# A change to a kernel

A Trainium2 kernel in Tile. Each change is traced through the code before it is run; then its result is given, and at the end why.

## The inputs

The reference program's inputs, by name, type and shape:

~~~text
x: float32 [4, 16, 16, 1024]
L0_conv_Wq: float32 [1024, 1024]
L0_conv_Wk: float32 [1024, 256]
L0_conv_Wv: float32 [1024, 256]
L0_conv_q_gamma: float32 [1024]
L0_conv_q_beta: float32 [1024]
L0_conv_q_mean: float32 [1024]
L0_conv_q_var: float32 [1024]
L0_conv_v_gamma: float32 [256]
L0_conv_v_beta: float32 [256]
L0_conv_v_mean: float32 [256]
L0_conv_v_var: float32 [256]
L0_conv_rel_pos_emb: float32 [31, 31, 256, 1]
L1_attn_W_attn: float32 [3072, 1024]
L1_attn_b_attn: float32 [3072]
L1_attn_W_proj: float32 [1024, 1024]
L1_attn_b_proj: float32 [1024]
L1_ffn_gate_w: float32 [1024, 8]
L1_ffn_gate_b: float32 [8]
L1_ffn_expert_w: float32 [8, 1024, 1024]
L1_ffn_expert_b: float32 [8, 1024]
~~~

## The kernel

This version passes the check below.

~~~python
from contextlib import ExitStack
import concourse.bass as bass
import concourse.tile as tile
from concourse import mybir
from concourse.bass import ts
from concourse.masks import make_causal_mask, make_identity, make_upper_triangular
from concourse._compat import with_exitstack
F32 = mybir.dt.float32
I32 = mybir.dt.int32
AF = mybir.ActivationFunctionType
ALU = mybir.AluOpType
AX = mybir.AxisListType
PSUM = bass.MemoryType.PSUM
P = 128
C = 1024
NC = C // P
B = 4
M = 256
TOK = B * M
NT = TOK // P
HEADS0 = 4
BH = B * HEADS0
SIDE = 16
REL = 2 * SIDE - 1
GROUP = 32
H = 16
D = C // H
NPAIR = H // 2
E = 8
HALF = 512
BN_EPS = 0.001
EPS = 1e-5
NEG = -1e29
THRESHOLD = 0.1
SLOTS = 5 * P
@with_exitstack
def kernel_body(
    ctx: ExitStack,
    tc: tile.TileContext,
    x: bass.AP,
    xT: bass.AP,
    Wq: bass.AP,
    Wk: bass.AP,
    Wv: bass.AP,
    q_gamma: bass.AP,
    q_beta: bass.AP,
    q_mean: bass.AP,
    q_var: bass.AP,
    v_gamma: bass.AP,
    v_beta: bass.AP,
    v_mean: bass.AP,
    v_var: bass.AP,
    embT: bass.AP,
    W_attnT: bass.AP,
    b_qk: bass.AP,
    b_v: bass.AP,
    W_projT: bass.AP,
    b_proj: bass.AP,
    gate_w: bass.AP,
    gate_b: bass.AP,
    expert_w: bass.AP,
    expert_b: bass.AP,
    out: bass.AP,
):
    nc = tc.nc
    const = ctx.enter_context(tc.tile_pool(name="const", bufs=1))
    xpool = ctx.enter_context(tc.tile_pool(name="xpool", bufs=1))
    big = ctx.enter_context(tc.tile_pool(name="big", bufs=2))
    wpool = ctx.enter_context(tc.tile_pool(name="wpool", bufs=2))
    small = ctx.enter_context(tc.tile_pool(name="small", bufs=4))
    ps = ctx.enter_context(tc.tile_pool(name="ps", bufs=3, space=PSUM))
    def big_tile(name):
        return big.tile([P, NC, TOK], F32, tag="big", name=name)
    def w_tile(name, *parts, pool=None):
        w = (pool or wpool).tile([P, NC, HALF], F32, tag="w", name=name)
        at = 0
        for part in parts:
            n = part.shape[1]
            nc.sync.dma_start(w[:, :, at : at + n], part.rearrange("(c p) n -> p c n", p=P))
            at += n
        return w
    def mm(name):
        return ps.tile([P, HALF], F32, tag="mm", name=name)
    def tr(name):
        return ps.tile([P, HALF], F32, tag="tr", name=name)
    def inverse_root(dst, var, eps):
        nc.vector.tensor_scalar(dst, var, eps, None, ALU.add)
        nc.scalar.activation(dst, dst, AF.Sqrt)
        nc.vector.reciprocal(dst, dst)
    ident = const.tile([P, P], F32, tag="ident", name="ident")
    make_identity(nc, ident)
    xs = [xpool.tile([P, C], F32, tag=f"x{t}", name=f"x{t}") for t in range(NT)]
    with ExitStack() as layer0:
        l0 = layer0.enter_context(tc.tile_pool(name="l0", bufs=1))
        xn = big_tile("xn")
        for c in range(NC):
            nc.sync.dma_start(xn[:, c, :], xT[ts(c, P), :])
        w_kv = w_tile("w_kv", Wk, Wv)
        vp = l0.tile([P, 4, 2], F32, tag="vp", name="vp")
        for i, a in enumerate((v_gamma, v_beta, v_mean, v_var)):
            nc.gpsimd.dma_start(vp[:, i, :], a)
        emb = l0.tile([P, 2, REL, REL], F32, tag="emb", name="emb")
        nc.gpsimd.dma_start(emb.rearrange("p c i j -> p c (i j)"), embT)
        for t in range(NT):
            nc.scalar.dma_start(xs[t], x[ts(t, P), :])
        v_T = l0.tile([P, 2, TOK], F32, tag="v_T", name="v_T")
        lc = l0.tile([P, B, 2, M], F32, tag="lc", name="lc")
        q0 = big.tile([P, 2, SIDE, SIDE, BH], F32, tag="big", name="q0")
        with tc.tile_pool(name="proj", bufs=1) as proj, tc.tile_pool(name="projw", bufs=2) as projw:
            average = proj.tile([P, P], F32, tag="average", name="average")
            nc.vector.memset(average, 0.0)
            for g in range(P // GROUP):
                nc.vector.memset(average[ts(g, GROUP), ts(g, GROUP)], 1.0 / GROUP)
            for c in range(NC):
                stats = small.tile([P, B, 6], F32, tag="gn_stats", name=f"gn_stats{c}")
                mv = small.tile([P, B, 2], F32, tag="gn_mv", name=f"gn_mv{c}")
                for b in range(B):
                    nc.vector.bn_stats(stats[:, b, :], xn[:, c, ts(b, M)])
                    nc.vector.bn_aggr(mv[:, b, :], stats[:, b, :])
                pm = tr(f"gn_pm{c}")
                nc.tensor.matmul(pm[:, :B], average, mv[:, :, 0], start=True, stop=True)
                mean = small.tile([P, B], F32, tag="gn_mean", name=f"gn_mean{c}")
                nc.vector.tensor_copy(mean, pm[:, :B])
                spread = small.tile([P, B], F32, tag="gn_spread", name=f"gn_spread{c}")
                nc.vector.tensor_sub(spread, mv[:, :, 0], mean)
                nc.vector.tensor_mul(spread, spread, spread)
                nc.vector.tensor_add(spread, spread, mv[:, :, 1])
                pv = tr(f"gn_pv{c}")
                nc.tensor.matmul(pv[:, :B], average, spread, start=True, stop=True)
                rstd = small.tile([P, B], F32, tag="gn_rstd", name=f"gn_rstd{c}")
                inverse_root(rstd, pv[:, :B], EPS)
                for b in range(B):
                    nc.vector.tensor_scalar(
                        xn[:, c, ts(b, M)],
                        xn[:, c, ts(b, M)],
                        mean[:, b : b + 1],
                        rstd[:, b : b + 1],
                        ALU.subtract,
                        ALU.mult,
                    )
            inverse_root(vp[:, 3, :], vp[:, 3, :], BN_EPS)
            nc.vector.tensor_mul(vp[:, 0, :], vp[:, 0, :], vp[:, 3, :])
            nc.vector.tensor_mul(vp[:, 2, :], vp[:, 2, :], vp[:, 0, :])
            nc.vector.tensor_sub(vp[:, 1, :], vp[:, 1, :], vp[:, 2, :])
            q_scale = proj.tile([P, C], F32, tag="q_scale", name="q_scale")
            q_shift = proj.tile([P, C], F32, tag="q_shift", name="q_shift")
            with tc.tile_pool(name="bn", bufs=1) as bn:
                mean = bn.tile([P, C], F32, tag="q_mean", name="q_mean_sb")
                var = bn.tile([P, C], F32, tag="q_var", name="q_var_sb")
                for t, a in ((q_scale, q_gamma), (q_shift, q_beta), (mean, q_mean), (var, q_var)):
                    nc.gpsimd.dma_start(t, a.partition_broadcast(P))
                inverse_root(var, var, BN_EPS)
                nc.vector.tensor_mul(q_scale, q_scale, var)
                nc.vector.tensor_mul(mean, mean, q_scale)
                nc.vector.tensor_sub(q_shift, q_shift, mean)
            k_T = proj.tile([P, 2, B, 4, 64], F32, tag="k_T", name="k_T")
            for t in range(NT):
                pk = mm(f"pk{t}")
                for c in range(NC):
                    nc.tensor.matmul(
                        pk[:, :M], xn[:, c, ts(t, P)], w_kv[:, c, :M], start=(c == 0), stop=(c == NC - 1)
                    )
                top = small.tile([P, 1], F32, tag="k_top", name=f"k_top{t}")
                nc.vector.tensor_reduce(top, pk[:, :M], AX.X, ALU.max, negate=True)
                k_e = projw.tile([P, M], F32, tag="k_e", name=f"k_e{t}")
                total = small.tile([P, 1], F32, tag="k_total", name=f"k_total{t}")
                nc.scalar.activation(k_e, pk[:, :M], AF.Exp, bias=top, accum_out=total)
                nc.vector.reciprocal(total, total)
                nc.vector.tensor_scalar(k_e, k_e, total, None, ALU.mult)
                pt = tr(f"pkt{t}")
                for j in range(2):
                    nc.tensor.transpose(pt[:, ts(j, P)], k_e[:, ts(j, P)], ident)
                nc.vector.tensor_copy(
                    k_T[:, :, t // 2, :, ts(t % 2, 32)],
                    pt[:, : 2 * P].rearrange("p (j d k) -> p j k d", j=2, k=4),
                )
            for j in range(2):
                for th in range(2):
                    pv = mm(f"pv{j}_{th}")
                    for c in range(NC):
                        nc.tensor.matmul(
                            pv,
                            w_kv[:, c, M + j * P : M + (j + 1) * P],
                            xn[:, c, ts(th, HALF)],
                            start=(c == 0),
                            stop=(c == NC - 1),
                        )
                    nc.scalar.activation(
                        v_T[:, j, ts(th, HALF)],
                        pv,
                        AF.Identity,
                        bias=vp[:, 1, j : j + 1],
                        scale=vp[:, 0, j : j + 1],
                    )
            for kc in range(2):
                w_q = w_tile(f"w_q{kc}", Wq[:, ts(kc, HALF)])
                for t in range(NT):
                    pq = mm(f"pq{kc}_{t}")
                    for c in range(NC):
                        nc.tensor.matmul(
                            pq, xn[:, c, ts(t, P)], w_q[:, c, :], start=(c == 0), stop=(c == NC - 1)
                        )
                    q_s = projw.tile([P, HALF], F32, tag="q_s", name=f"q_s{kc}_{t}")
                    nc.vector.tensor_mul(q_s, pq, q_scale[:, ts(kc, HALF)])
                    for hl in range(2):
                        rows = slice(hl * 64, hl * 64 + 64)
                        for kl in range(2):
                            nc.vector.tensor_add(
                                q0[kl * 64 : kl * 64 + 64, kc, :, :, 2 * t + hl].rearrange("p i j -> p (i j)"),
                                q_s[rows, ts(kl, M)],
                                q_shift[rows, kc * HALF + kl * M : kc * HALF + (kl + 1) * M],
                            )
            for b in range(B):
                pl = mm(f"pl{b}")
                for kc in range(2):
                    for j in range(2):
                        nc.tensor.matmul(
                            pl[:, ts(kc, M)],
                            k_T[:, j, b, 2 * kc : 2 * kc + 2, :].rearrange("p k d -> p (k d)"),
                            v_T[:, j, ts(b, M)],
                            start=(j == 0),
                            stop=(j == 1),
                        )
                nc.scalar.copy(lc[:, b, :, :].rearrange("p k v -> p (k v)"), pl)
        S2 = SIDE // 2
        s0 = big.tile([P, 2, SIDE, SIDE, BH], F32, tag="big", name="s0")
        tpool = layer0.enter_context(tc.tile_pool(name="tpool", bufs=2))
        for R, first, n_i in ((1, 0, 16), (2, 0, 15), (0, 8, 8), (3, 0, 7)):
            rows = min(S2, REL - S2 * R)
            parts = rows * SIDE
            group = 2 if n_i > S2 else 4
            T = tpool.tile([P, n_i, SIDE, BH], F32, tag="T", name=f"T{R}", padded_shape=[P, SIDE, SIDE, BH])
            for n0 in range(0, SIDE, group):
                pT = mm(f"pT{R}_{n0}")
                out_T = pT[:parts, : group * BH * n_i].rearrange("p (j i h) -> p j i h", j=group, h=BH)
                for g in range(group):
                    nj = n0 + g
                    at = SIDE - 1 - nj
                    window = tpool.tile([P, 2, rows, SIDE], F32, tag="window", name=f"window{R}_{nj}", bufs=4, padded_shape=[P, 2, S2, SIDE])
                    nc.gpsimd.tensor_copy(window, emb[:, :, S2 * R : S2 * R + rows, at : at + SIDE])
                    for kc in range(2):
                        nc.tensor.matmul(
                            out_T[:, g, :, :],
                            window[:, kc, :, :].rearrange("p i j -> p (i j)"),
                            q0[:, kc, first : first + n_i, nj, :],
                            start=(kc == 0),
                            stop=(kc == 1),
                        )
                evict = nc.scalar.copy if n0 // group % 2 == 0 else nc.vector.tensor_copy
                evict(T[:parts, :, n0 : n0 + group, :].rearrange("p i j h -> p j i h"), out_T)
            for i in range(n_i):
                ni = first + i
                start = S2 * R + ni - SIDE + 1
                for mh in range(2):
                    lo, hi = max(start, mh * S2), min(start + rows, mh * S2 + S2)
                    if lo < hi:
                        nc.sync.dma_start(
                            s0[(lo - mh * S2) * SIDE : (hi - mh * S2) * SIDE, mh, ni, :, :],
                            T[(lo - start) * SIDE : (hi - start) * SIDE, i, :, :],
                        )
        for t in range(NT):
            b, nt = divmod(t, 2)
            for hp in range(2):
                py = mm(f"pyc{t}_{hp}")
                for hl in range(2):
                    bh = b * HEADS0 + 2 * hp + hl
                    for kc in range(2):
                        nc.tensor.matmul(
                            py[:, ts(hl, M)],
                            q0[:, kc, ts(nt, S2), :, bh].rearrange("p i j -> p (i j)"),
                            lc[:, b, kc, :],
                            start=(kc == 0),
                            stop=(kc == 1),
                        )
                nc.vector.tensor_add(xs[t][:, ts(hp, HALF)], xs[t][:, ts(hp, HALF)], py)
        for t in range(NT):
            b, nt = divmod(t, 2)
            for hp in range(2):
                py = mm(f"pyp{t}_{hp}")
                for hl in range(2):
                    bh = b * HEADS0 + 2 * hp + hl
                    for mh in range(2):
                        nc.tensor.matmul(
                            py[:, ts(hl, M)],
                            s0[:, mh, ts(nt, S2), :, bh].rearrange("p i j -> p (i j)"),
                            v_T[:, mh, ts(b, M)],
                            start=(mh == 0),
                            stop=(mh == 1),
                        )
                nc.vector.tensor_add(xs[t][:, ts(hp, HALF)], xs[t][:, ts(hp, HALF)], py)
    def layer_norm(pool, t, dst, name):
        stats = small.tile([P, 2, 6], F32, tag="ln_stats", name=f"{name}_stats{t}")
        for j in range(2):
            nc.vector.bn_stats(stats[:, j, :], xs[t][:, ts(j, HALF)])
        mv = small.tile([P, 2], F32, tag="ln_mv", name=f"{name}_mv{t}")
        nc.vector.bn_aggr(mv, stats)
        rstd = small.tile([P, 1], F32, tag="ln_rstd", name=f"{name}_rstd{t}")
        inverse_root(rstd, mv[:, 1:2], EPS)
        ln = pool.tile([P, C], F32, tag="ln", name=f"{name}{t}")
        nc.vector.tensor_scalar(ln, xs[t], mv[:, 0:1], rstd, ALU.subtract, ALU.mult)
        for j in range(2):
            pt = tr(f"{name}_pt{t}_{j}")
            for c in range(4):
                nc.tensor.transpose(pt[:, ts(c, P)], ln[:, (4 * j + c) * P : (4 * j + c + 1) * P], ident)
            to = dst[:, 4 * j : 4 * j + 4, ts(t, P)]
            of = pt.rearrange("p (c n) -> p c n", c=4)
            if j == 0:
                nc.scalar.copy(to, of)
            else:
                nc.vector.tensor_copy(to, of)
    with ExitStack() as attention:
        wpool3 = attention.enter_context(tc.tile_pool(name="wpool3", bufs=1))
        l1 = attention.enter_context(tc.tile_pool(name="l1", bufs=1))
        mask = l1.tile([P, 3, P], F32, tag="mask", name="mask")
        nc.gpsimd.memset(mask[:, 1, :], 0.0)
        make_causal_mask(nc, mask[:, 0, :], NEG)
        make_causal_mask(nc, mask[:, 2, :], NEG)
        bqk = l1.tile([P, 2 * NPAIR], F32, tag="bqk", name="bqk")
        nc.gpsimd.dma_start(bqk, b_qk)
        bv = l1.tile([P, C], F32, tag="bv", name="bv")
        nc.gpsimd.dma_start(bv, b_v.partition_broadcast(P))
        ln1 = big_tile("ln1")
        with tc.tile_pool(name="ln1w", bufs=2) as ln1w:
            bp = ln1w.tile([P, C], F32, tag="bp", name="bp", bufs=1)
            nc.gpsimd.dma_start(bp, b_proj.partition_broadcast(P))
            for t in range(NT):
                layer_norm(ln1w, t, ln1, "ln1")
                nc.gpsimd.tensor_add(xs[t], xs[t], bp)
        l1w = attention.enter_context(tc.tile_pool(name="l1w", bufs=2))
        w_qk, w_v, qk, v1 = {}, {}, {}, {}
        def project_qk(pair, part, th):
            g = pair // 2
            if part == 0 and th == 0:
                if pair % 2 == 0:
                    w_qk[g] = w_tile(f"w_qk{g}", W_attnT[:, ts(g, M)], W_attnT[:, C + g * M : C + (g + 1) * M])
                qk[pair] = l1w.tile([P, 2, TOK], F32, tag="qk", name=f"qk{pair}")
            pq = mm(f"pqk{pair}_{part}_{th}")
            at = part * M + (pair % 2) * P
            for c in range(NC):
                nc.tensor.matmul(
                    pq, w_qk[g][:, c, at : at + P], ln1[:, c, ts(th, HALF)], start=(c == 0), stop=(c == NC - 1)
                )
            n = part * NPAIR + pair
            nc.scalar.activation(
                qk[pair][:, part, ts(th, HALF)], pq, AF.Identity, bias=bqk[:, n : n + 1]
            )
        def project_v(g, tp):
            if tp == 0:
                if g % 2 == 0:
                    w_v[g // 2] = w_tile(f"w_v{g // 2}", W_attnT[:, 2 * C + (g // 2) * HALF : 2 * C + (g // 2 + 1) * HALF], pool=wpool3)
                v1[g] = l1w.tile([P, NT, M], F32, tag="v1", name=f"v1_{g}")
            pv = mm(f"pv1_{g}_{tp}")
            for i in range(2):
                for c in range(NC):
                    nc.tensor.matmul(
                        pv[:, ts(i, M)],
                        ln1[:, c, ts(2 * tp + i, P)],
                        w_v[g // 2][:, c, ts(g % 2, M)],
                        start=(c == 0),
                        stop=(c == NC - 1),
                    )
            nc.vector.tensor_add(
                v1[g][:, 2 * tp : 2 * tp + 2, :],
                pv.rearrange("p (i n) -> p i n", i=2),
                bv[:, ts(g, M)].unsqueeze(1).to_broadcast([P, 2, M]),
            )
        def projections(pair):
            units = [lambda a=a, th=th: project_qk(pair, a, th) for a in range(2) for th in range(2)]
            if pair % 2 == 0:
                units += [lambda tp=tp: project_v(pair // 2, tp) for tp in range(4)]
            return units
        def scores(pair, b):
            psc = ps.tile([P, 2, HALF], F32, tag="sc", name=f"sc{pair}_{b}", bufs=1)
            for h in range(2):
                rows = slice(h * D, h * D + D)
                for qt in range(2):
                    nc.tensor.matmul(
                        psc[:, h, qt * P : qt * P + (qt + 1) * P],
                        qk[pair][rows, 0, b * M + qt * P : b * M + (qt + 1) * P],
                        qk[pair][rows, 1, b * M : b * M + (qt + 1) * P],
                        start=True,
                        stop=True,
                    )
            s = l1w.tile([P, 2, 3 * P], F32, tag="s", name=f"s{pair}_{b}")
            nc.vector.scalar_tensor_tensor(
                s,
                psc[:, :, : 3 * P],
                1.0 / D**0.5,
                mask.rearrange("p a b -> p (a b)").unsqueeze(1).to_broadcast([P, 2, 3 * P]),
                ALU.mult,
                ALU.add,
            )
            top = small.tile([P, 2, 2], F32, tag="top", name=f"top{pair}_{b}")
            total = small.tile([P, 2, 2], F32, tag="total", name=f"total{pair}_{b}")
            for qt in range(2):
                cols = slice(qt * P, qt * P + (qt + 1) * P)
                nc.vector.tensor_reduce(top[:, qt, :], s[:, :, cols], AX.X, ALU.max, negate=True)
                for h in range(2):
                    nc.scalar.activation(
                        s[:, h, cols],
                        s[:, h, cols],
                        AF.Exp,
                        bias=top[:, qt, h : h + 1],
                        accum_out=total[:, qt, h : h + 1],
                    )
            nc.vector.reciprocal(total, total)
            return s, total
        def values(pair, b, s, total):
            g, off = pair // 2, (pair % 2) * P
            s_T = l1w.tile([P, 2, 3 * P], F32, tag="s_T", name=f"s_T{pair}_{b}")
            for h in range(2):
                pt = tr(f"pst{pair}_{b}_{h}")
                for i in range(3):
                    nc.tensor.transpose(pt[:, ts(i, P)], s[:, h, ts(i, P)], ident)
                nc.scalar.copy(s_T[:, h, :], pt[:, : 3 * P])
            pa = mm(f"pa{pair}_{b}")
            for h in range(2):
                for i, (qt, kt) in enumerate(((0, 0), (1, 0), (1, 1))):
                    nc.tensor.matmul(
                        pa[:, qt * P + h * D : qt * P + (h + 1) * D],
                        s_T[:, h, ts(i, P)],
                        v1[g][:, 2 * b + kt, off + h * D : off + (h + 1) * D],
                        start=(kt == 0),
                        stop=(kt == qt),
                    )
            y = l1w.tile([P, 2, P], F32, tag="y", name=f"y{pair}_{b}")
            nc.vector.tensor_mul(
                y.rearrange("p q (h d) -> p (q h) d", h=2),
                pa[:, :M].rearrange("p (q d) -> p q d", d=D),
                total.rearrange("p q h -> p (q h)").unsqueeze(2).to_broadcast([P, 4, D]),
            )
            pt = tr(f"pyt{pair}_{b}")
            for qt in range(2):
                nc.tensor.transpose(pt[:, ts(qt, P)], y[:, qt, :], ident)
            nc.vector.tensor_copy(y_T[:, pair, ts(b, M)], pt[:, :M])
        y_T = big_tile("y_T")
        for unit in projections(0):
            unit()
        waiting = None
        for pair in range(NPAIR):
            ahead = projections(pair + 1) if pair + 1 < NPAIR else []
            n = len(ahead) // B
            for b in range(B):
                now = (pair, b, *scores(pair, b))
                for unit in ahead[b * n : (b + 1) * n]:
                    unit()
                if waiting is not None:
                    values(*waiting)
                waiting = now
        values(*waiting)
    dram = ctx.enter_context(tc.tile_pool(name="dram", bufs=1, space=bass.MemoryType.DRAM))
    rows = dram.tile([TOK, C + E], F32, name="rows")
    lists = [dram.tile([TOK, 1], I32, name=f"list{e}") for e in range(E)]
    with tc.tile_pool(name="l2", bufs=1) as l2, tc.tile_pool(name="l2w", bufs=2) as l2w:
        gw = l2.tile([P, NC, E], F32, tag="gw", name="gw")
        nc.gpsimd.dma_start(gw, gate_w.rearrange("(c p) e -> p c e", p=P))
        gb = l2.tile([P, E], F32, tag="gb", name="gb")
        nc.gpsimd.dma_start(gb, gate_b.partition_broadcast(P))
        eb = l2.tile([E, C], F32, tag="eb", name="eb")
        nc.gpsimd.dma_start(eb, expert_b)
        token = l2.tile([P, NT], I32, tag="token", name="token")
        nc.gpsimd.iota(token, pattern=[[P, NT]], base=0, channel_multiplier=1)
        from_end = l2.tile([P, NT], F32, tag="from_end", name="from_end")
        nc.vector.tensor_copy(from_end, token)
        nc.vector.tensor_scalar(from_end, from_end, -1.0, TOK - 1.0, ALU.mult, ALU.add)
        before = l2.tile([P, P], F32, tag="before", name="before")
        make_upper_triangular(nc, before, diag=False)
        ones = l2.tile([P, P], F32, tag="ones", name="ones")
        nc.vector.memset(ones, 1.0)
        kept = l2.tile([P, E], F32, tag="kept", name="kept")
        nc.vector.memset(kept, 0.0)
        g_T = l2.tile([E, TOK], F32, tag="g_T", name="g_T")
        w_p = [w_tile(f"w_p{j}", W_projT[:, ts(j, HALF)]) for j in range(2)]
        def expert_weights(e, name):
            w = big_tile(f"{name}{e}")
            for j in range(2):
                nc.sync.dma_start(
                    w[:, :, ts(j, HALF)], expert_w[e][:, ts(j, HALF)].rearrange("(c p) n -> p c n", p=P)
                )
            return w
        w_first = expert_weights(0, "w_e")
        def project_out(t):
            for j in range(2):
                po = mm(f"po{t}_{j}")
                for c in range(NC):
                    nc.tensor.matmul(
                        po, y_T[:, c, ts(t, P)], w_p[j][:, c, :], start=(c == 0), stop=(c == NC - 1)
                    )
                nc.vector.tensor_add(xs[t][:, ts(j, HALF)], xs[t][:, ts(j, HALF)], po)
        def route(t):
            stats = small.tile([P, 2, 6], F32, tag="ln_stats", name=f"ln2_stats{t}")
            for j in range(2):
                nc.vector.bn_stats(stats[:, j, :], xs[t][:, ts(j, HALF)])
            mv = small.tile([P, 2], F32, tag="ln_mv", name=f"ln2_mv{t}")
            nc.vector.bn_aggr(mv, stats)
            rstd = small.tile([P, 1], F32, tag="ln_rstd", name=f"ln2_rstd{t}")
            inverse_root(rstd, mv[:, 1:2], EPS)
            row = l2w.tile([P, C + E], F32, tag="row", name=f"row{t}")
            nc.vector.tensor_scalar(row[:, :C], xs[t], mv[:, 0:1], rstd, ALU.subtract, ALU.mult)
            row_T = l2w.tile([P, NC, P], F32, tag="row_T", name=f"row_T{t}")
            transpose_rows(row, row_T, f"row{t}")
            pg = tr(f"pg{t}")
            for c in range(NC):
                nc.tensor.matmul(pg[:, :E], row_T[:, c, :], gw[:, c, :], start=(c == 0), stop=(c == NC - 1))
            gates = row[:, C:]
            top = small.tile([P, 1], F32, tag="g_top", name=f"g_top{t}")
            fix = small.tile([P, 1], F32, tag="g_fix", name=f"g_fix{t}")
            keep = small.tile([P, E], F32, tag="g_keep", name=f"g_keep{t}")
            nc.vector.tensor_add(gates, pg[:, :E], gb)
            nc.vector.tensor_reduce(top, gates, AX.X, ALU.max, negate=True)
            nc.scalar.activation(gates, gates, AF.Exp, bias=top)
            nc.vector.tensor_reduce(top, gates, AX.X, ALU.add)
            nc.vector.reciprocal(top, top)
            nc.vector.tensor_scalar(gates, gates, top, None, ALU.mult)
            nc.vector.tensor_scalar(keep, gates, THRESHOLD, None, ALU.is_ge)
            nc.vector.tensor_mul(gates, gates, keep)
            nc.vector.tensor_reduce(top, gates, AX.X, ALU.add)
            nc.vector.tensor_scalar(fix, top, 0.0, None, ALU.is_equal)
            nc.vector.tensor_add(top, top, fix)
            nc.vector.reciprocal(top, top)
            nc.vector.tensor_scalar(gates, gates, top, None, ALU.mult)
            pp = tr(f"pp{t}")
            nc.tensor.matmul(pp[:, :E], before, keep, start=True, stop=False)
            nc.tensor.matmul(pp[:, :E], ones, kept, start=False, stop=True)
            nc.vector.tensor_add(kept, kept, keep)
            place = small.tile([P, E], F32, tag="place", name=f"place{t}")
            nc.vector.tensor_scalar(place, keep, -1.0, 1.0, ALU.mult, ALU.add)
            nc.vector.tensor_scalar(place, place, from_end[:, t : t + 1], None, ALU.mult)
            nc.vector.tensor_add(place, place, pp[:, :E])
            at = small.tile([P, 3, E], I32, tag="at", name=f"at{t}")
            nc.vector.tensor_copy(at[:, 0, :], place)
            nc.vector.tensor_scalar(at[:, 1, :], at[:, 0, :], P - 1, 3, ALU.bitwise_and, ALU.logical_shift_left)
            nc.vector.tensor_scalar(at[:, 2, :], at[:, 0, :], 7, None, ALU.logical_shift_right)
            nc.vector.tensor_tensor(at[:, 0, :], at[:, 1, :], at[:, 2, :], ALU.bitwise_or)
            for e in range(E):
                nc.gpsimd.indirect_dma_start(
                    out=lists[e],
                    out_offset=bass.IndirectOffsetOnAxis(ap=at[:, 0, e : e + 1], axis=0),
                    in_=token[:, t : t + 1],
                    in_offset=None,
                )
            nc.sync.dma_start(rows[ts(t, P), :], row)
            pt = tr(f"pgt{t}")
            nc.tensor.transpose(pt[:E, :P], gates, ident)
            nc.vector.tensor_copy(g_T[:, ts(t, P)], pt[:E, :P])
        def transpose_rows(row, row_T, name):
            for j in range(2):
                pt = tr(f"{name}_pt{j}")
                for c in range(4):
                    nc.tensor.transpose(pt[:, ts(c, P)], row[:, (4 * j + c) * P : (4 * j + c + 1) * P], ident)
                to = row_T[:, 4 * j : 4 * j + 4, :]
                of = pt.rearrange("p (c n) -> p c n", c=4)
                if j == 0:
                    nc.scalar.copy(to, of)
                else:
                    nc.vector.tensor_copy(to, of)
        for t in range(NT):
            project_out(t)
            if t:
                route(t - 1)
        route(NT - 1)
        pn = tr("pn")
        nc.tensor.matmul(pn[:, :E], ones, kept, start=True, stop=True)
        most = l2.tile([P, 1], F32, tag="most", name="most")
        nc.vector.tensor_reduce(most, pn[:, :E], AX.X, ALU.max)
        most_i = l2.tile([P, 1], I32, tag="most_i", name="most_i")
        nc.vector.tensor_copy(most_i, most)
        for t in range(NT):
            for j in range(2):
                acc = xs[t][:, ts(j, HALF)]
                pb = mm(f"pb{j}_{t}")
                nc.tensor.matmul(pb, g_T[:, ts(t, P)], eb[:, ts(j, HALF)], start=True, stop=True)
                nc.vector.tensor_add(acc, acc, pb)
            nc.sync.dma_start(out[ts(t, P), :], xs[t])
        indices = []
        for e in range(E):
            index = l2.tile([P, NT], I32, tag=f"index{e}", name=f"index{e}")
            nc.sync.dma_start(index, lists[e].rearrange("(p k) o -> p (k o)", p=P))
            indices.append(index)
        def experts(first, last, name):
            jobs = [(e, k) for e in range(E) for k in range(first, last)]
            def fetch(e, k):
                row = l2w.tile([P, C + E], F32, tag="xg", name=f"{name}_xg{e}_{k}", bufs=4)
                nc.gpsimd.indirect_dma_start(
                    out=row,
                    out_offset=None,
                    in_=rows,
                    in_offset=bass.IndirectOffsetOnAxis(ap=indices[e][:, k : k + 1], axis=0),
                )
                return row
            def turn(e, k, row):
                row_T = l2w.tile([P, NC, P], F32, tag="xg_T", name=f"{name}_xg_T{e}_{k}", bufs=3)
                transpose_rows(row, row_T, f"{name}_xg{e}_{k}")
                return row_T
            def multiply(e, k, w, row, row_T):
                y = l2w.tile([P, C], F32, tag="ye", name=f"{name}_ye{e}_{k}", bufs=3)
                for j in range(2):
                    pe = mm(f"{name}_pe{e}_{k}_{j}")
                    for c in range(NC):
                        nc.tensor.matmul(
                            pe, row_T[:, c, :], w[:, c, ts(j, HALF)], start=(c == 0), stop=(c == NC - 1)
                        )
                    gate = row[:, C + e : C + e + 1]
                    if j == 0:
                        nc.scalar.mul(y[:, ts(j, HALF)], pe, gate)
                    else:
                        nc.vector.tensor_scalar(y[:, ts(j, HALF)], pe, gate, None, ALU.mult)
                nc.gpsimd.indirect_dma_start(
                    out=out,
                    out_offset=bass.IndirectOffsetOnAxis(ap=indices[e][:, k : k + 1], axis=0),
                    in_=y,
                    in_offset=None,
                    compute_op=ALU.add,
                )
            w = {0: w_first} if first == 0 else {0: expert_weights(0, name)}
            ready = []
            fetched = [(*jobs[0], fetch(*jobs[0])), (*jobs[1], fetch(*jobs[1]))]
            ready = [(*fetched[0], turn(*fetched[0]))]
            for n, (e, k) in enumerate(jobs):
                if k == first and e + 1 < E:
                    w[e + 1] = expert_weights(e + 1, name)
                if n + 2 < len(jobs):
                    fetched.append((*jobs[n + 2], fetch(*jobs[n + 2])))
                if n + 1 < len(jobs):
                    ready.append((*fetched[n + 1], turn(*fetched[n + 1])))
                _, _, row, row_T = ready[n]
                multiply(e, k, w[e], row, row_T)
        experts(0, SLOTS // P, "w_e")
        count = nc.values_load(most_i[0:1, 0:1])
        with tc.If(count > SLOTS):
            experts(SLOTS // P, NT, "w_r")
def _laid_out(inputs):
    import numpy as np
    def get(name):
        return np.asarray(inputs[name])
    def columns(a):
        return a.reshape(-1, P).T
    x = get("x").reshape(TOK, C)
    w_attn, b_attn = get("L1_attn_W_attn"), get("L1_attn_b_attn")
    emb = get("L0_conv_rel_pos_emb").reshape(REL * REL, 64, 2, 2).transpose(3, 1, 2, 0)
    return {
        "x": x,
        "xT": x.T,
        "Wq": get("L0_conv_Wq"),
        "Wk": get("L0_conv_Wk"),
        "Wv": get("L0_conv_Wv"),
        "q_gamma": get("L0_conv_q_gamma"),
        "q_beta": get("L0_conv_q_beta"),
        "q_mean": get("L0_conv_q_mean"),
        "q_var": get("L0_conv_q_var"),
        "v_gamma": columns(get("L0_conv_v_gamma")),
        "v_beta": columns(get("L0_conv_v_beta")),
        "v_mean": columns(get("L0_conv_v_mean")),
        "v_var": columns(get("L0_conv_v_var")),
        "embT": emb.reshape(P, 2, REL * REL),
        "W_attnT": w_attn.T,
        "b_qk": columns(b_attn[: 2 * C]),
        "b_v": b_attn[2 * C :],
        "W_projT": get("L1_attn_W_proj").T,
        "b_proj": get("L1_attn_b_proj"),
        "gate_w": get("L1_ffn_gate_w"),
        "gate_b": get("L1_ffn_gate_b"),
        "expert_w": get("L1_ffn_expert_w"),
        "expert_b": get("L1_ffn_expert_b"),
    }
def kernel(**inputs):
    import numpy as np
    import concourse.bacc as bacc
    from concourse.bass_utils import run_bass_kernel_spmd
    nc = bacc.Bacc("TRN2", target_bir_lowering=False, num_devices=1)
    arrays, args = {}, []
    for name, a in _laid_out(inputs).items():
        a = np.ascontiguousarray(a)
        arrays[f"in_{name}_dram"] = a
        args.append(nc.dram_tensor(f"in_{name}_dram", a.shape, mybir.dt.from_np(a.dtype), kind="ExternalInput").ap())
    args.append(nc.dram_tensor("out_0_dram", (TOK, C), F32, kind="ExternalOutput").ap())
    with tile.TileContext(nc) as tc:
        kernel_body(tc, *args)
    r = run_bass_kernel_spmd(nc, [arrays], core_ids=[0])
    return r.results[0]["out_0_dram"].reshape(B, SIDE, SIDE, C)
~~~

## The check

Each version is built for the chip and then run in the instruction-level simulator with its race detector on. The run must end, and the outputs must be finite and agree with the reference within bounds. A version can fail by a data race, a semaphore race, a deadlock, NaN or inf, wrong values, a read of memory that it has not written, or a refusal by the build. The simulator fills memory that was never written with NaN and refuses most reads of bytes that still belong to an earlier tile. Tile gives a tile its slot at its first write; tiles of one tag take their slots in the order in which the code first writes them, while other ready work may be reordered; a deadlock over slots is found when the kernel is built.

## Change 1, to the kernel above

~~~diff
--- before.py
+++ after.py
@@ -456,20 +456,19 @@
         nc.gpsimd.dma_start(gw, gate_w.rearrange("(c p) e -> p c e", p=P))
         gb = l2.tile([P, E], F32, tag="gb", name="gb")
         nc.gpsimd.dma_start(gb, gate_b.partition_broadcast(P))
-        eb = l2.tile([E, C], F32, tag="eb", name="eb")
-        nc.gpsimd.dma_start(eb, expert_b)
         token = l2.tile([P, NT], I32, tag="token", name="token")
         nc.gpsimd.iota(token, pattern=[[P, NT]], base=0, channel_multiplier=1)
-        from_end = l2.tile([P, NT], F32, tag="from_end", name="from_end")
-        nc.vector.tensor_copy(from_end, token)
+        from_end = l2.tile([P, NT, E], F32, tag="from_end", name="from_end")
+        nc.vector.tensor_copy(from_end, token.unsqueeze(2).to_broadcast([P, NT, E]))
         nc.vector.tensor_scalar(from_end, from_end, -1.0, TOK - 1.0, ALU.mult, ALU.add)
+        nc.vector.tensor_scalar(from_end[:, :, 0], from_end[:, :, 0], float(P), None, ALU.subtract)
         before = l2.tile([P, P], F32, tag="before", name="before")
         make_upper_triangular(nc, before, diag=False)
         ones = l2.tile([P, P], F32, tag="ones", name="ones")
         nc.vector.memset(ones, 1.0)
         kept = l2.tile([P, E], F32, tag="kept", name="kept")
         nc.vector.memset(kept, 0.0)
-        g_T = l2.tile([E, TOK], F32, tag="g_T", name="g_T")
+        kept_short = l2.tile([P, 1], F32, tag="kept_short", name="kept_short")
         w_p = [w_tile(f"w_p{j}", W_projT[:, ts(j, HALF)]) for j in range(2)]
         def expert_weights(e, name):
             w = big_tile(f"{name}{e}")
@@ -477,17 +476,26 @@
                 nc.sync.dma_start(
                     w[:, :, ts(j, HALF)], expert_w[e][:, ts(j, HALF)].rearrange("(c p) n -> p c n", p=P)
                 )
-            return w
-        w_first = expert_weights(0, "w_e")
-        def project_out(t):
+            bias = l2w.tile([P, C], F32, tag="bias", name=f"{name}_bias{e}")
+            nc.scalar.dma_start(bias, expert_b[e].partition_broadcast(P))
+            return w, bias
+        def project_out(t, j):
+            po = mm(f"po{t}_{j}")
+            for c in range(NC):
+                nc.tensor.matmul(po, y_T[:, c, ts(t, P)], w_p[j][:, c, :], start=(c == 0), stop=(c == NC - 1))
+            nc.vector.tensor_add(xs[t][:, ts(j, HALF)], xs[t][:, ts(j, HALF)], po)
+        def transpose_rows(row, row_T, name):
             for j in range(2):
-                po = mm(f"po{t}_{j}")
-                for c in range(NC):
-                    nc.tensor.matmul(
-                        po, y_T[:, c, ts(t, P)], w_p[j][:, c, :], start=(c == 0), stop=(c == NC - 1)
-                    )
-                nc.vector.tensor_add(xs[t][:, ts(j, HALF)], xs[t][:, ts(j, HALF)], po)
-        def route(t):
+                pt = tr(f"{name}_pt{j}")
+                for c in range(4):
+                    nc.tensor.transpose(pt[:, ts(c, P)], row[:, (4 * j + c) * P : (4 * j + c + 1) * P], ident)
+                to = row_T[:, 4 * j : 4 * j + 4, :]
+                of = pt.rearrange("p (c n) -> p c n", c=4)
+                if j == 0:
+                    nc.scalar.copy(to, of)
+                else:
+                    nc.vector.tensor_copy(to, of)
+        def normalise(t):
             stats = small.tile([P, 2, 6], F32, tag="ln_stats", name=f"ln2_stats{t}")
             for j in range(2):
                 nc.vector.bn_stats(stats[:, j, :], xs[t][:, ts(j, HALF)])
@@ -499,6 +507,8 @@
             nc.vector.tensor_scalar(row[:, :C], xs[t], mv[:, 0:1], rstd, ALU.subtract, ALU.mult)
             row_T = l2w.tile([P, NC, P], F32, tag="row_T", name=f"row_T{t}")
             transpose_rows(row, row_T, f"row{t}")
+            return row, row_T
+        def route(t, row, row_T):
             pg = tr(f"pg{t}")
             for c in range(NC):
                 nc.tensor.matmul(pg[:, :E], row_T[:, c, :], gw[:, c, :], start=(c == 0), stop=(c == NC - 1))
@@ -523,16 +533,18 @@
             nc.tensor.matmul(pp[:, :E], before, keep, start=True, stop=False)
             nc.tensor.matmul(pp[:, :E], ones, kept, start=False, stop=True)
             nc.vector.tensor_add(kept, kept, keep)
+            if t == NT - 2:
+                nc.vector.tensor_copy(kept_short, kept[:, 0:1])
             place = small.tile([P, E], F32, tag="place", name=f"place{t}")
             nc.vector.tensor_scalar(place, keep, -1.0, 1.0, ALU.mult, ALU.add)
-            nc.vector.tensor_scalar(place, place, from_end[:, t : t + 1], None, ALU.mult)
+            nc.vector.tensor_mul(place, place, from_end[:, t, :])
             nc.vector.tensor_add(place, place, pp[:, :E])
             at = small.tile([P, 3, E], I32, tag="at", name=f"at{t}")
             nc.vector.tensor_copy(at[:, 0, :], place)
             nc.vector.tensor_scalar(at[:, 1, :], at[:, 0, :], P - 1, 3, ALU.bitwise_and, ALU.logical_shift_left)
             nc.vector.tensor_scalar(at[:, 2, :], at[:, 0, :], 7, None, ALU.logical_shift_right)
             nc.vector.tensor_tensor(at[:, 0, :], at[:, 1, :], at[:, 2, :], ALU.bitwise_or)
-            for e in range(E):
+            for e in range(1 if t == NT - 1 else 0, E):
                 nc.gpsimd.indirect_dma_start(
                     out=lists[e],
                     out_offset=bass.IndirectOffsetOnAxis(ap=at[:, 0, e : e + 1], axis=0),
@@ -540,51 +552,27 @@
                     in_offset=None,
                 )
             nc.sync.dma_start(rows[ts(t, P), :], row)
-            pt = tr(f"pgt{t}")
-            nc.tensor.transpose(pt[:E, :P], gates, ident)
-            nc.vector.tensor_copy(g_T[:, ts(t, P)], pt[:E, :P])
-        def transpose_rows(row, row_T, name):
+        indices = {}
+        def read_list(e):
+            indices[e] = l2.tile([P, NT], I32, tag=f"index{e}", name=f"index{e}")
+            n = NT - 1 if e == 0 else NT
+            nc.sync.dma_start(indices[e][:, :n], lists[e].rearrange("(p k) o -> p (k o)", p=P)[:, :n])
+        def weighted(e, gate, row_T, w, bias, name):
+            y = l2w.tile([P, C], F32, tag="ye", name=f"{name}_ye", bufs=3)
             for j in range(2):
-                pt = tr(f"{name}_pt{j}")
-                for c in range(4):
-                    nc.tensor.transpose(pt[:, ts(c, P)], row[:, (4 * j + c) * P : (4 * j + c + 1) * P], ident)
-                to = row_T[:, 4 * j : 4 * j + 4, :]
-                of = pt.rearrange("p (c n) -> p c n", c=4)
-                if j == 0:
-                    nc.scalar.copy(to, of)
-                else:
-                    nc.vector.tensor_copy(to, of)
-        for t in range(NT):
-            project_out(t)
-            if t:
-                route(t - 1)
-        route(NT - 1)
-        pn = tr("pn")
-        nc.tensor.matmul(pn[:, :E], ones, kept, start=True, stop=True)
-        most = l2.tile([P, 1], F32, tag="most", name="most")
-        nc.vector.tensor_reduce(most, pn[:, :E], AX.X, ALU.max)
-        most_i = l2.tile([P, 1], I32, tag="most_i", name="most_i")
-        nc.vector.tensor_copy(most_i, most)
-        for t in range(NT):
-            for j in range(2):
-                acc = xs[t][:, ts(j, HALF)]
-                pb = mm(f"pb{j}_{t}")
-                nc.tensor.matmul(pb, g_T[:, ts(t, P)], eb[:, ts(j, HALF)], start=True, stop=True)
-                nc.vector.tensor_add(acc, acc, pb)
-            nc.sync.dma_start(out[ts(t, P), :], xs[t])
-        indices = []
-        for e in range(E):
-            index = l2.tile([P, NT], I32, tag=f"index{e}", name=f"index{e}")
-            nc.sync.dma_start(index, lists[e].rearrange("(p k) o -> p (k o)", p=P))
-            indices.append(index)
-        def experts(first, last, name):
-            jobs = [(e, k) for e in range(E) for k in range(first, last)]
+                pe = mm(f"{name}_pe{j}")
+                for c in range(NC):
+                    nc.tensor.matmul(pe, row_T[:, c, :], w[:, c, ts(j, HALF)], start=(c == 0), stop=(c == NC - 1))
+                nc.vector.tensor_add(y[:, ts(j, HALF)], pe, bias[:, ts(j, HALF)])
+                nc.scalar.mul(y[:, ts(j, HALF)], y[:, ts(j, HALF)], gate)
+            return y
+        def experts(jobs, w, biases, name, dense=None):
             def fetch(e, k):
                 row = l2w.tile([P, C + E], F32, tag="xg", name=f"{name}_xg{e}_{k}", bufs=4)
                 nc.gpsimd.indirect_dma_start(
                     out=row,
                     out_offset=None,
-                    in_=rows,
+                    in_=rows[: TOK - P, :] if e == 0 else rows,
                     in_offset=bass.IndirectOffsetOnAxis(ap=indices[e][:, k : k + 1], axis=0),
                 )
                 return row
@@ -592,43 +580,65 @@
                 row_T = l2w.tile([P, NC, P], F32, tag="xg_T", name=f"{name}_xg_T{e}_{k}", bufs=3)
                 transpose_rows(row, row_T, f"{name}_xg{e}_{k}")
                 return row_T
-            def multiply(e, k, w, row, row_T):
-                y = l2w.tile([P, C], F32, tag="ye", name=f"{name}_ye{e}_{k}", bufs=3)
-                for j in range(2):
-                    pe = mm(f"{name}_pe{e}_{k}_{j}")
-                    for c in range(NC):
-                        nc.tensor.matmul(
-                            pe, row_T[:, c, :], w[:, c, ts(j, HALF)], start=(c == 0), stop=(c == NC - 1)
-                        )
-                    gate = row[:, C + e : C + e + 1]
-                    if j == 0:
-                        nc.scalar.mul(y[:, ts(j, HALF)], pe, gate)
-                    else:
-                        nc.vector.tensor_scalar(y[:, ts(j, HALF)], pe, gate, None, ALU.mult)
+            fetched = [(*job, fetch(*job)) for job in jobs[:2]]
+            if dense:
+                dense()
+            ready = [turn(*fetched[0])]
+            for n, (e, k) in enumerate(jobs):
+                if n == 0 or jobs[n - 1][0] != e:
+                    if e + 1 < E:
+                        w[e + 1], biases[e + 1] = expert_weights(e + 1, name)
+                if n + 2 < len(jobs):
+                    fetched.append((*jobs[n + 2], fetch(*jobs[n + 2])))
+                if n + 1 < len(jobs):
+                    ready.append(turn(*fetched[n + 1]))
+                gate = fetched[n][2][:, C + e : C + e + 1]
+                y = weighted(e, gate, ready[n], w[e], biases[e], f"{name}{e}_{k}")
+                to = out[: TOK - P, :] if e == 0 else out
                 nc.gpsimd.indirect_dma_start(
-                    out=out,
+                    out=to,
                     out_offset=bass.IndirectOffsetOnAxis(ap=indices[e][:, k : k + 1], axis=0),
                     in_=y,
                     in_offset=None,
                     compute_op=ALU.add,
                 )
-            w = {0: w_first} if first == 0 else {0: expert_weights(0, name)}
-            ready = []
-            fetched = [(*jobs[0], fetch(*jobs[0])), (*jobs[1], fetch(*jobs[1]))]
-            ready = [(*fetched[0], turn(*fetched[0]))]
-            for n, (e, k) in enumerate(jobs):
-                if k == first and e + 1 < E:
-                    w[e + 1] = expert_weights(e + 1, name)
-                if n + 2 < len(jobs):
-                    fetched.append((*jobs[n + 2], fetch(*jobs[n + 2])))
-                if n + 1 < len(jobs):
-                    ready.append((*fetched[n + 1], turn(*fetched[n + 1])))
-                _, _, row, row_T = ready[n]
-                multiply(e, k, w[e], row, row_T)
-        experts(0, SLOTS // P, "w_e")
+        w0, bias0 = expert_weights(0, "w_e")
+        for t in range(NT):
+            project_out(t, 0)
+            if t:
+                tile_of_rows = normalise(t - 1)
+            project_out(t, 1)
+            if t:
+                route(t - 1, *tile_of_rows)
+                nc.sync.dma_start(out[ts(t - 1, P), :], xs[t - 1])
+        read_list(0)
+        last = normalise(NT - 1)
+        def last_tile():
+            route(NT - 1, *last)
+            y = weighted(0, last[0][:, C : C + 1], last[1], w0, bias0, "dense")
+            nc.vector.tensor_add(xs[NT - 1], xs[NT - 1], y)
+            nc.sync.dma_start(out[ts(NT - 1, P), :], xs[NT - 1])
+            for e in range(1, E):
+                read_list(e)
+            pn = tr("pn")
+            nc.tensor.matmul(pn[:, :E], ones, kept, start=True, stop=True)
+            need = l2.tile([P, E], F32, tag="need", name="need")
+            nc.vector.tensor_copy(need, pn[:, :E])
+            pn0 = tr("pn0")
+            nc.tensor.matmul(pn0[:, 0:1], ones, kept_short, start=True, stop=True)
+            nc.vector.tensor_scalar(need[:, 0:1], pn0[:, 0:1], float(P), None, ALU.add)
+            most = l2.tile([P, 1], F32, tag="most", name="most")
+            nc.vector.tensor_reduce(most, need, AX.X, ALU.max)
+            nc.vector.tensor_copy(most_i, most)
+        most_i = l2.tile([P, 1], I32, tag="most_i", name="most_i")
+        S = SLOTS // P
+        jobs = [(e, k) for e in range(E) for k in range(S - 1 if e == 0 else S)]
+        experts(jobs, {0: w0}, {0: bias0}, "w_e", last_tile)
         count = nc.values_load(most_i[0:1, 0:1])
         with tc.If(count > SLOTS):
-            experts(SLOTS // P, NT, "w_r")
+            w0, bias0 = expert_weights(0, "w_r")
+            jobs = [(e, k) for e in range(E) for k in (range(S - 1, NT - 1) if e == 0 else range(S, NT))]
+            experts(jobs, {0: w0}, {0: bias0}, "w_r")
 def _laid_out(inputs):
     import numpy as np
     def get(name):
~~~

### Trace

1. The hunks, in order.
- `eb` and `g_T` go. `from_end` becomes [128, 8, 8], with column e=0 lowered by 128. `kept_short` [128, 1] is new.
- `expert_weights` also loads `bias` [128, 1024] (tag "bias", `l2w`, 2 slots). `project_out` is split by j. `normalise` is split off `route`.
- `route` takes `row`, `row_T`, copies `kept_short` at t=6, multiplies by `from_end[:, t, :]` and skips the `lists[0]` scatter at t=7.
- The `pgt` transposes, `pb` matmuls and final store loop go. `read_list` and `weighted` are new. Gather and scatter for e=0 use the first 896 rows.
- New driver: per-tile stores to `out`, `last_tile`, new job lists, `need`, `most_i`.

2. Places for e≥1. A kept token gets the number of kept tokens before it. A dropped token g gets 1023 − g + kept_before = 1023 − dropped_before. This is a permutation of 0..1023, since `from_end[:, t, e]` = 1023 − g for e≥1.

3. Places for e=0. `from_end[:, t, 0]` = 895 − g. Tokens 0..895 are scattered, kept from 0 upward and dropped from 895 downward: a permutation of 0..895.
- The address is `(place & 127) << 3 | place >> 7`, so k = place>>7 runs 0..6 for every p. `read_list(0)` reads `[:, :7]`, exactly the written entries. Column 7 of `indices[0]` is never written.
- Is it read? Jobs for e=0 use `range(S - 1)` = 0..3, and `range(S - 1, NT - 1)` = 4..6 in the `If`. Column 7 is never addressed.
- At t=7, e=0, `place` can go negative: token 1023 dropped gives −128 + kept_before. The shifts on `at` stay integers, and `range(1 if t == NT - 1 else 0, E)` leaves that column unused.

4. DRAM reads in program order. `read_list(0)` follows `route(6)`, the last writer of `lists[0]`.
- `fetch(0,0)` and `fetch(0,1)` come before `route(7)` and read `rows[: TOK - P, :]`, written by routes 0..6. Index values are at most 895, inside the view.
- The first fetch with e=1 is job 4, traced at n=2, after `dense()` wrote `rows[896:]` and ran `read_list(1..7)`. `indices[1]` exists by then.
- The list read is a strided DMA of 128 runs of 28 bytes, with a contiguous last dim.

5. `out`. Tiles 0..6 are stored after both halves `project_out(t-1, 0/1)`, traced one trip earlier. Tile 7 is stored in `last_tile` after `tensor_add(xs[NT - 1], xs[NT - 1], y)`.
- Scatter-adds come later in program order, on the AP `out` or its prefix. The Trainium skill (DMA: Bandwidth & Descriptors) warns that an accumulating DMA beside another access of the same bytes loses writes, and that indices must be unique within one scatter.
- Each column of `indices[e]` holds distinct tokens by steps 2 and 3. The destination APs overlap those of the stores and of each other, so Tile's tracking of write-after-write orders them.

6. `normalise(t-1)` sits between `project_out(t, 0)` and `project_out(t, 1)` and reads only `xs[t-1]`, which is complete. `normalise(7)` follows the loop. `route` writes `row[:, C:]` before the `rows` store, and `transpose_rows` reads only `[:C]`.

7. Values. The old sum was Σ g_e·(xW_e) + Σ g_e·b_e. The new one is g_e·(xW_e + b_e) per gathered row, and dropped rows have gate 0.
- Tile 7 with expert 0 is computed densely with gate `last[0][:, C : C + 1]`, read after `route(7)` normalises it.
- The branch: e=0 covers 512 places unconditionally. `need[:, 0]` = count over tiles 0..6 + 128 exceeds 640 exactly when that count exceeds 512. For e≥1, 640 places against `pn`.
- `kept_short` is copied after `tensor_add(kept, kept, keep)` at t=6, so it covers tiles 0..6. The threshold agrees with the job lists.

8. Tag "big", 2 slots. `y_T` holds one until `project_out(7, 1)`. `w_e0` takes the slot `ln1` left. `w_e1` is traced at n=0 and needs the slot of `y_T`, which is free after the loop. `w_e2` (n=4) waits for `w_e0`, whose last readers are job 3 and the dense product, both earlier.
- Tag "bias" follows the same pattern: bias0 and bias1 fill both slots, and bias2 waits for the `tensor_add`s of job 3.
- Can the `bias` DMA block the ScalarE queue ahead of work that job 3 needs? Job 3's `scalar.mul`s and turns are traced before it, and nothing that frees bias0 depends on later code. No cycle forms.
- In the `If`, `w_r0` and `w_r1` take slots whose readers all precede the block.

9. Other tags.
- "row" and "row_T" (2 slots each): row6 and row7 are live together, and row7 stays until the dense product. No later tile of either tag exists.
- "xg" (4 slots): the fetch of n+2 leaves n, n+1 and n+2 live.
- "xg_T" (3 slots): two are live.
- "ye" (3 slots): dense, then one per job, each freed by its add or scatter.
- PSUM: "mm" 3 banks, "tr" 3, "sc" 2, 8 in total and unchanged. `pn` and `pn0` are single groups with `start=True`, each read at once.

10. SBUF per partition in this phase, in KiB.
- Outer pools: const 0.5, xpool 32, big 64, wpool 32, small about 3 to 4.
- `l2w`: row 2×4128 B, row_T 8, xg 4×4128 B, xg_T 12, ye 12, bias 8, about 64.2.
- `l2`: loses `eb` and `g_T` (4 each) and keeps about 2.5.
- The total is about 199 against about 208. Net growth is a few hundred bytes: +8 for bias, −8 for the removed tiles, plus small tiles.

11. Operands.
- `tensor_add(y, pe, bias)` has one PSUM input, which the Trainium skill (PSUM — Partial Sum Buffer) allows for VectorE.
- `nc.scalar.mul(y, y, gate)` is in place in SBUF with a [128,1] fp32 pointer.
- `token.unsqueeze(2).to_broadcast` is a step-0 source. `from_end[:, :, 0]` has step 8 within the partition.
- The `bias` load on `nc.scalar` is fp32 to fp32 with a broadcast source: no cast and no accumulate, so HWDGE is legal.
- `most_i` is bound before `experts` calls `last_tile`, and written there before `values_load`.
- `pn0[:, 0:1]` is a one-column fp32 matmul output inside one bank.

12. Weighing. No certain fault was found. The riskiest new access is the e=0 gather issued before `rows[896:]` is written. It is closed by `in_=rows[: TOK - P, :] if e == 0 else rows` together with indices of at most 895. Next is the partial read of `lists[0]`, closed by `[:, :n]` with n=7. A residual risk is a build refusal over the broadcast DMA on the ScalarE queue, the one-column matmul or slot ordering. The forecast is a pass.

Verdict before the run: it passes the check (chance of passing: 77 in 100).

### Result

The version passed the check. It also gave the right result on a Trainium2 chip.

## Why change 1 passed

A near version read memory that it had not written, or went out of bounds:

~~~text
RuntimeError: Attempt to read data for DRAM tensor list0_3561 accessed memory that's partially uninitialized
~~~

From that version to this one:

~~~diff
--- before.py
+++ after.py
@@ -556,5 +556,6 @@
         def read_list(e):
             indices[e] = l2.tile([P, NT], I32, tag=f"index{e}", name=f"index{e}")
-            nc.sync.dma_start(indices[e], lists[e].rearrange("(p k) o -> p (k o)", p=P))
+            n = NT - 1 if e == 0 else NT
+            nc.sync.dma_start(indices[e][:, :n], lists[e].rearrange("(p k) o -> p (k o)", p=P)[:, :n])
         def weighted(e, gate, row_T, w, bias, name):
             y = l2w.tile([P, C], F32, tag="ye", name=f"{name}_ye", bufs=3)
~~~

The weak place is `lists[0]`. The deciding rule comes from the check and its message: a DMA may not read DRAM bytes that nothing wrote.

After the change, `range(1 if t == NT - 1 else 0, E)` scatters only tokens 0..895 into `lists[0]`, and the lowered `from_end[:, :, 0]` makes their places a permutation of 0..895. The address is `(place & 127) << 3 | place >> 7`, with `place >> 7` at most 6. So the 128 entries at addresses 8p + 7 stay unwritten.

The near version loaded all 1024 entries with `dma_start(indices[e], lists[e].rearrange(...))`, and its message names `list0_3561` as partially uninitialized. This version sets `n = NT - 1 if e == 0 else NT` and slices both sides with `[:, :n]`, so it reads the 896 written entries. The jobs for expert 0 use k = 0..3, and 4..6 inside the `If`, so column 7 of `indices[0]` is never read.

The original kernel made the same full read, and experts 1..7 still do. There all eight tiles scatter a permutation of 0..1023, which fills the list.

Since column 7 goes unused, the near version's extra read would likely be harmless on a chip (not run). This version's chip run gave the right result.

The trace in hindsight. Step 3 decided it: places 0..895 and a read of `[:, :7]`, exactly the written entries. Step 12 ranked this read second, behind the early gather.

Step 10 has false numbers. "keeps about 2.5": the `l2` tiles add up to 1932 bytes, 1.9 KiB. "small about 3 to 4": its 17 tags take 444 × 4 = 1776 bytes before padding. "about 199" is about 196 before padding; the margin only grows.

Step 5 rested on an assumption about Tile ordering the indirect scatter-adds on `out`; the race detector reported nothing. The build settles step 12's doubts on the broadcast `bias` DMA, the one-column matmul and slot order.

To carry over. When a change stops one tile from scattering into an index list, map the remaining places through the address swizzle and compare the entries written with every entry that the read-back DMA covers, including columns that no job uses later.
